# A change to a kernel

A Trainium2 kernel in raw Bass. Each change is traced through the code before it is run; then its result is given, and at the end why.

## The inputs

From the reference program:

~~~python
kernel_name = 'mk_adj_resnorm_d2_adj_r2_35a902'
_drawn_inputs = setup_inputs
def setup_inputs(seed: int=0):
    np.random.seed(seed)
    _w = jnp.asarray
    def _rec_inputs():
        import jax
        import jax.numpy as jnp
        _gk = jax.random.key(seed)
        x = 7.22e-05 + 1 * jax.random.normal(jax.random.fold_in(_gk, 1), (4096, 256), jnp.float32)
        _w = (1.0 + jnp.arange(4096, dtype=jnp.float32)) ** (-0.5)
        _w = _w / _w.mean()
        _pij = jnp.clip(0.00390625 * _w[:, None] * _w[None, :], 0.0, 1.0)
        _a = jax.random.uniform(jax.random.fold_in(_gk, 2), (4096, 4096)) < _pij
        _a = jnp.logical_or(_a, jnp.eye(4096, dtype=bool))
        _af = _a.astype(jnp.float32)
        _af = _af * jax.random.uniform(jax.random.fold_in(_gk, 3), (4096, 4096), jnp.float32, 0.05, 1)
        adj = _af
        return (x, adj)
    x, adj = _rec_inputs()
    def _L0_gnn_setup():
        import jax, jax.numpy as jnp
        import numpy as np
        N = 8192
        F_IN = 256
        F_OUT = 256
        key = jax.random.key(seed)
        k = jax.random.split(key, 6)
        h = jax.random.normal(k[0], (N, F_IN), dtype=jnp.float32)
        adj = jax.random.uniform(k[1], (N, N), dtype=jnp.float32)
        W_neigh = jax.random.normal(k[2], (F_OUT, F_IN), dtype=jnp.float32) * (1.0 / np.sqrt(F_IN))
        b_neigh = jax.random.normal(k[3], (F_OUT,), dtype=jnp.float32) * 0.01
        W_self = jax.random.normal(k[4], (F_OUT, F_IN), dtype=jnp.float32) * (1.0 / np.sqrt(F_IN))
        b_self = jax.random.normal(k[5], (F_OUT,), dtype=jnp.float32) * 0.01
        return {'h': h, 'adj': adj, 'W_neigh': W_neigh, 'b_neigh': b_neigh, 'W_self': W_self, 'b_self': b_self}
    _L0_gnn_all = _L0_gnn_setup()
    _L0_gnn_in = {k: v for k, v in _L0_gnn_all.items() if k in ('W_neigh', 'b_neigh', 'W_self', 'b_self')}
    del _L0_gnn_all
    def _L1_gnn_setup():
        import jax, jax.numpy as jnp
        import numpy as np
        N = 4096
        DIN = 256
        DOUT = 256
        key = jax.random.key(seed)
        k1, k2, k3 = jax.random.split(key, 3)
        x = jax.random.normal(k1, (N, DIN), dtype=jnp.float32)
        adj = jax.random.uniform(k2, (N, N), dtype=jnp.float32)
        W = jax.random.normal(k3, (DIN, DOUT), dtype=jnp.float32) * (1.0 / np.sqrt(DIN))
        b = jnp.zeros((DOUT,), dtype=jnp.float32)
        return {'x': x, 'adj': adj, 'W': W, 'b': b}
    _L1_gnn_all = _L1_gnn_setup()
    _L1_gnn_in = {k: v for k, v in _L1_gnn_all.items() if k in ('W', 'b')}
    del _L1_gnn_all
    return {'x': x, 'adj': adj, 'L0_gnn_W_neigh': _L0_gnn_in['W_neigh'], 'L0_gnn_b_neigh': _L0_gnn_in['b_neigh'], 'L0_gnn_W_self': _L0_gnn_in['W_self'], 'L0_gnn_b_self': _L0_gnn_in['b_self'], 'L1_gnn_W': _L1_gnn_in['W'], 'L1_gnn_b': _L1_gnn_in['b']}
def setup_inputs(seed=0):
    import zlib
    import numpy as np
    out = dict(_drawn_inputs(seed))
    spreads = {'L1_gnn_b': (0.0, 0.1)}
    factors = {'L0_gnn_b_neigh': 8.0, 'L0_gnn_b_self': 8.0}
    for name, (base, spread) in spreads.items():
        noise = np.random.default_rng([zlib.crc32(name.encode()), seed]).standard_normal(out[name].shape)
        drawn = base * np.exp(spread * noise) if base else spread * noise
        out[name] = jnp.asarray(drawn.astype(out[name].dtype))
    for name, factor in factors.items():
        out[name] = (out[name] * factor).astype(out[name].dtype)
    return out
~~~

## The kernel

This version passes the check below. Lines that stand in the diff are not repeated here, as marked.

~~~python
import numpy as np
import concourse.bass as bass
from concourse import mybir
from contextlib import ExitStack
N = 4096
F = 256
P = 128
FH = F // P
JT = N // P
IB = 512
NB = N // IB
TB = IB // P
UJ = 2
NU = JT // UJ
UW = UJ * IB
RING = 4
# ... lines 17 to 22 stand in the diff
def build(nc, x_nat, xt_in, adj_in, wn_in, bn_in, ws_in, bs_in, w1_in, b1_in, out):
    f32 = mybir.dt.float32
    f32r = mybir.dt.float32r
    ALU = mybir.AluOpType
    ACT = mybir.ActivationFunctionType
    ctx = ExitStack()
    with ctx:
        def sb(name, shape, dt=f32):
            return ctx.enter_context(nc.sbuf_tensor(name, shape, dt))
        def sem(name):
            return ctx.enter_context(nc.semaphore(name))
        x1_dram = nc.dram_tensor("x1_scratch", [NB, TB, P, F], f32, kind="Internal").ap()
        xs = sb("xs", [P, JT, 2, F], f32r)
        zs = sb("zs", [P, ZOWN, 2, F], f32r)
        raw = sb("raw", [P, RING, UW])
        hi = sb("hi", [P, RING, UW], f32r)
        lo = sb("lo", [P, RING, UW], f32r)
        acc = sb("acc", [P, 2, UW])
        st_hi = sb("st_hi", [P, FH, IB], f32r)
        st_lo = sb("st_lo", [P, FH, IB], f32r)
        xt = sb("xt_sb", [P, FH, IB])
        wn = sb("wn_sb", [P, 2, FH, F], f32r)
        ws = sb("ws_sb", [P, 2, FH, F], f32r)
        w1_hi, w1_lo = xs[:, TB], xs[:, TB + 1]
        res = sb("res", [P, TB, F])
        tt = sb("tt", [P, TB, F])
        bias0 = sb("bias0", [P, F])
        bias1 = sb("bias1", [P, F])
        bias_s = sb("bias_s", [P, F])
        ones = sb("ones", [P, 1])
        marks = sb("marks", [P, 3])
        root_in = sb("root_in", [P, 2 * TB])
        root = sb("root", [P, 2 * TB])
        inv_root = sb("inv_root", [P, 2 * TB])
        newton = sb("newton", [P, 2 * TB])
        rstd = inv_root[:, 0:TB]
        pos = sb("pos", [P, TB])
        rdeg = sb("rdeg", [P, TB])
        d_all = sb("d_all", [P, JT])
        d_cur = sb("d_cur", [P, TB])
        stats = sb("stats", [P, TB, 6])
        mv = sb("mv", [P, TB, 2])
        sums = sb("sums", [P, TB])
        nmean = sb("nmean", [P, TB])
        squares = sb("squares", [P, TB])
        nmr = sb("nmr", [P, TB])
# ... lines 69 to 75 stand in the diff
        tt_stored = sem("tt_stored")
        ones_set = sem("ones_set")
        xh_ready, xl_ready = sem("xh_ready"), sem("xl_ready")
        wh_ready, wl_ready = sem("wh_ready"), sem("wl_ready")
        xth_ready, xtl_ready = sem("xth_ready"), sem("xtl_ready")
        h_ready, l_ready, acc_done = sem("h_ready"), sem("l_ready"), sem("acc_done")
        acc_folded = sem("acc_folded")
        unit_done = sem("unit_done")
        sth_ready, stl_ready = sem("sth_ready"), sem("stl_ready")
        rs_summed, rs_copied = sem("rs_summed"), sem("rs_copied")
        tile_done, tile_read = sem("tile_done"), sem("tile_read")
        root_ready, root_taken = sem("root_ready"), sem("root_taken")
        mean_ready, squares_ready = sem("mean_ready"), sem("squares_ready")
        norm_ready = sem("norm_ready")
        x1_ready, zh_ready, z_ready = sem("x1_ready"), sem("zh_ready"), sem("z_ready")
        half_done, y_ready = sem("half_done"), sem("y_ready")
        dve_chain = sem("dve_chain")
        block = ctx.enter_context(nc.Block())
        def slot(u):
            return u % RING
        def is_last(e):
            return isinstance(e, int) and e == NB - 1
# ... lines 98 to 104 stand in the diff
            return (res, tt)[c % 2][:, :, :]
        def z_tile(t, e):
# ... lines 107 to 112 stand in the diff
            return (w1_lo if part else w1_hi)[:, k, :]
        def stationary(layer, part, jt, f):
            if layer == 0:
                return xs[:, jt, part, f * P:(f + 1) * P]
            src = zs[:, jt] if jt < ZOWN else xs[:, jt - ZOWN]
            return src[:, part, f * P:(f + 1) * P]
        def layers(eng, one_block, last_epilogue):
            for layer in range(2):
                one_block(layer, 0, 0, None if layer == 0 else (0, NB - 1))
                with eng.Fori(1, NB - 1, 2) as b:
                    one_block(layer, b, 1, (layer, b - 1))
                    one_block(layer, b + 1, 0, (layer, b))
                one_block(layer, NB - 1, 1, (layer, NB - 2))
            last_epilogue((1, NB - 1))
        @block.sync
# ... lines 128 to 146 stand in the diff
                sp.dma_start(xt[:, :, :], xt_in[b]).then_inc(xt_full, 16)
            def load_residual(layer, e):
                if layer == 1:
                    sp.wait_ge(tt_stored, (NB + 1) * 16)
                rows = x_nat[e] if layer == 0 else x1_dram[e].rearrange("t p f -> p t f")
                sp.dma_start(res[:, :, :], rows).then_inc(res_full, 16)
            def one_block(layer, b, parity, epi):
# ... lines 154 to 160 stand in the diff
                        else:
                            sp.wait_ge(l_ready, g0 + (u - RING + 1))
                        if layer == 0 or (is_first(b) and u < RING):
                            sp.wait_ge(acc_done, g0 + (u - RING + 1))
                    sp.dma_start(raw[:, slot(u), :], adj_in[b, u]).then_inc(raw_full[slot(u)], 16)
# ... lines 166 to 186 stand in the diff
        def _(pool):
            pool.memset(ones[:, :], 1.0).then_inc(ones_set, 1)
            pool.memset(marks[:, 0:1], 0.0).then_inc(tt_stored, 16)
        @block.scalar
        def _(act):
            def split_hi(dst, src):
                return act.activation(dst, src, ACT.Copy)
            def prologue(b, v):
                if v == xt_unit(b):
                    act.wait_ge(xt_full, (b + 1) * 16)
                    if not is_first(b):
                        act.wait_ge(tile_done, b * TB)
                    split_hi(st_hi[:, :, :], xt[:, :, :]).then_inc(xth_ready, 1)
            def before_unit(n, parity, v):
                if v == 3:
                    act.wait_ge(unit_done, (n + 1) * NU)
                    split_hi(st_hi[:, :, :], ps_main[parity][:, :, :]).then_inc(sth_ready, 1)
            def square_tiles(n, pair):
                act.wait_ge(mean_ready, n * 2 + (pair + 1))
                for t in (2 * pair, 2 * pair + 1):
                    act.activation(ps_epi[:, t, 0:F], tt[:, t, :], ACT.Square, bias=nmean[:, t:t + 1],
                                   accum_out=squares[:, t:t + 1]).then_inc(squares_ready, 1)
            def norm_tile(n, t):
                if t == 0:
                    act.wait_ge(norm_ready, n + 1)
                act.activation(tt[:, t, :], tt[:, t, :], ACT.Identity, bias=nmr[:, t:t + 1],
                               scale=rstd[:, t:t + 1]).then_inc(x1_ready, 1)
            def z_hi(n, e, t):
                act.wait_ge(x1_ready, n * TB + (t + 1))
                act.activation(z_tile(t, e)[:, 0, 0, :], tt[:, t, :], ACT.Copy,
                               scale=d_cur[:, t:t + 1]).then_inc(zh_ready, 1)
            def after_unit(layer, e, v):
                n = e + layer * NB
                if v in (8, 10):
                    square_tiles(n, v // 2 - 4)
                if v == 11:
                    act.wait_ge(root_ready, n + 1)
                    m = 2 * TB if layer == 0 else TB
                    act.activation(root[:, 0:m], root_in[:, 0:m], ACT.Sqrt).then_inc(root_taken, 1)
                if v == 13:
                    norm_tile(n, 0)
                    norm_tile(n, 1)
                    if layer == 0:
                        z_hi(n, e, 0)
                if v == 14:
                    norm_tile(n, 2)
                    norm_tile(n, 3)
                    if layer == 0:
                        z_hi(n, e, 1)
                if v == 15:
                    if layer == 0:
                        z_hi(n, e, 2)
                        z_hi(n, e, 3)
                    act.wait_ge(x1_ready, (n + 1) * TB)
                    dst = (x1_dram if layer == 0 else out)[e]
                    act.dma_start(dst.rearrange("t p f -> p t f"), tt[:, :, :]).then_inc(tt_stored, 16)
            def one_block(layer, b, parity, epi):
                g0 = b * NU + layer * NB * NU
# ... lines 245 to 259 stand in the diff
                            split_hi(ws[:, 0], xt[:, :, F:2 * F]).then_inc(wh_ready, 1)
                    else:
                        before_unit(epi[1] + epi[0] * NB, 1 - parity, u)
                        if layer == 1 and is_first(b) and u == 6:
                            act.wait_ge(w1_full, 16)
                            split_hi(w1_hi, xt[:, :, 0:F]).then_inc(wh_ready, 1)
                    if layer == 0:
                        prologue(b, u)
                    if epi is None and u < WHOLE:
                        continue
                    act.wait_ge(raw_full[slot(u)], (k0 + (u // RING + 1)) * 16)
                    if not (epi is None and u < RING):
                        act.wait_ge(unit_done, g0 + (u - RING + 1))
                    split_hi(hi[:, slot(u), :], raw[:, slot(u), :]).then_inc(h_ready, 1)
# ... lines 274 to 291 stand in the diff
        LINKS = (2 + 2 * TB + 4, 1 + TB + 4)
        @block.vector
        def _(dve):
            links = [0, 0]
            def link(ins):
                links[0] += 1
                return ins.then_inc(dve_chain, 1)
            def linked(but=0):
                dve.wait_ge(dve_chain, links[1] + links[0] - but)
            def split_lo(dst, src, hi_part):
                return dve.tensor_tensor(dst, src, hi_part.bitcast(f32), ALU.subtract)
            def prologue(b, v, p):
                if (v, p) == (xt_unit(b), 1):
                    dve.wait_ge(xth_ready, b + 1)
                    split_lo(st_lo[:, :, :], xt[:, :, :], st_hi[:, :, :]).then_inc(xtl_ready, 1)
            def begin(layer, e):
                links[0], links[1] = 0, e * LINKS[layer] + (NB * LINKS[0] if layer else 0)
            def degrees(e, p):
                sums_of_rows = ps_epi[:, TB - 1, 0:TB]
                if p == 0:
                    dve.wait_ge(rs_summed, e + 1)
                    link(dve.tensor_scalar(rdeg[:, :], sums_of_rows, EPS_DEG, None, ALU.add))
                if p == 1:
                    dve.tensor_scalar(pos[:, :], sums_of_rows, 0.0, None, ALU.is_gt)
                    linked()
                    link(dve.reciprocal(rdeg[:, :], rdeg[:, :]))
                if p == 2:
                    dve.tensor_scalar(root_in[:, TB:2 * TB], sums_of_rows, TINY, None, ALU.max)\
                       .then_inc(rs_copied, 1)
            def scale_product(layer, n, t):
                dve.wait_ge(tile_done, n * TB + (t + 1))
                if t == 0:
                    dve.wait_ge(tt_stored, (n + 1) * 16)
                    linked()
                ins = dve.scalar_tensor_tensor(
                    out=tt[:, t, :], in0=ps_epi[:, t, 0:F], scalar=(rdeg, d_cur)[layer][:, t:t + 1],
                    in1=(bias0, bias1)[layer][:, :], op0=ALU.mult, op1=ALU.add)
                if layer == 0:
                    link(ins)
                else:
                    ins.then_inc(tile_read, 1)
            def add_self(n, t):
                linked()
                dve.tensor_tensor(tt[:, t, :], ps_epi[:, t, F:2 * F], tt[:, t, :], ALU.add)\
                   .then_inc(tile_read, 1)
            def add_residual(n, t):
                if t == 0:
                    dve.wait_ge(res_full, (n + 1) * 16)
                dve.wait_ge(tile_read, n * TB + (t + 1))
                link(dve.scalar_tensor_tensor(out=tt[:, t, :], in0=tt[:, t, :], scalar=0.0, in1=res[:, t, :],
                                              op0=ALU.max, op1=ALU.add, accum_out=sums[:, t:t + 1]))
            def negate_means(pair):
                linked()
                at = slice(2 * pair, 2 * pair + 2)
                dve.tensor_scalar(nmean[:, at], sums[:, at], -1.0 / F, None, ALU.mult).then_inc(mean_ready, 1)
            def root_argument(n):
                dve.wait_ge(squares_ready, (n + 1) * TB)
                dve.tensor_scalar(root_in[:, 0:TB], squares[:, :], 1.0 / F, EPS_NORM, ALU.mult, ALU.add)\
                   .then_inc(root_ready, 1)
            def newton_step(layer, n, step):
                m = 2 * TB if layer == 0 else TB
                r, q, a = inv_root[:, 0:m], newton[:, 0:m], root_in[:, 0:m]
                if step == 0:
                    dve.wait_ge(root_taken, n + 1)
                    link(dve.reciprocal(r, root[:, 0:m]))
                if step == 1:
                    linked()
                    link(dve.scalar_tensor_tensor(out=q, in0=a, scalar=-0.5, in1=r, op0=ALU.mult, op1=ALU.mult))
                if step == 2:
                    linked()
                    link(dve.tensor_tensor(q, q, r, ALU.mult))
                if step == 3:
                    linked()
                    link(dve.scalar_tensor_tensor(out=r, in0=q, scalar=1.5, in1=r, op0=ALU.add, op1=ALU.mult))
            def norm_scales(layer, e):
                linked()
                if layer == 0:
                    r_sum = inv_root[:, TB:2 * TB]
                    dve.tensor_tensor(d_cur[:, :], r_sum, pos[:, :], ALU.mult)
                    dve.tensor_tensor(d_all[:, bass.ds(e * TB, TB)], r_sum, pos[:, :], ALU.mult)
                dve.tensor_tensor(nmr[:, :], nmean[:, :], rstd, ALU.mult).then_inc(norm_ready, 1)
            def z_lo(n, e, t):
                dve.wait_ge(zh_ready, n * TB + (t + 1))
                z = z_tile(t, e)
                dve.scalar_tensor_tensor(out=z[:, 0, 1, :], in0=tt[:, t, :], scalar=d_cur[:, t:t + 1],
                                         in1=z[:, 0, 0, :].bitcast(f32), op0=ALU.mult,
                                         op1=ALU.subtract).then_inc(z_ready, 1)
            def epilogue(layer, e, parity, v, p):
                n = e + layer * NB
                if (v, p) == (0, 0):
                    begin(layer, e)
                if (v, p) == (0, 1) and layer == 0:
                    dve.wait_ge(acc_done, (e + 1) * NU)
                    a = acc[:, parity, :]
                    dve.tensor_tensor(a[:, 0:IB], a[:, 0:IB], a[:, IB:UW], ALU.add).then_inc(acc_folded, 1)
                if (v, p) == (3, 0):
                    dve.wait_ge(sth_ready, n + 1)
                    split_lo(st_lo[:, :, :], ps_main[parity][:, :, :], st_hi[:, :, :]).then_inc(stl_ready, 1)
                if v == 4 and layer == 0:
                    degrees(e, p)
                if (v, p) == (4, 0) and layer == 1:
                    link(dve.tensor_copy(d_cur[:, :], d_all[:, bass.ds(e * TB, TB)]))
                if 5 <= v < 5 + TB:
                    if p == 0:
                        scale_product(layer, n, v - 5)
                    if p == 1 and layer == 0:
                        add_self(n, v - 5)
                    if p == 2:
                        add_residual(n, v - 5)
                if v in (7, 9) and p == 1:
                    negate_means((v - 7) // 2)
                if (v, p) == (11, 0):
                    root_argument(n)
                if (v, p) == (11, 2):
                    newton_step(layer, n, 0)
                if v == 12:
                    newton_step(layer, n, p + 1)
                if (v, p) == (13, 0):
                    norm_scales(layer, e)
                if v == 15 and layer == 0:
                    z_lo(n, e, p)
                    if p == 2:
                        z_lo(n, e, 3)
            def one_block(layer, b, parity, epi):
                g0 = b * NU + layer * NB * NU
                def place(u, p):
                    if epi is not None:
                        epilogue(*epi, 1 - parity, u, p)
                    if layer == 0:
# ... lines 421 to 432 stand in the diff
                        if u == 15:
                            dve.wait_ge(bias_full, 48)
                            dve.tensor_tensor(bias0[:, :], bias0[:, :], bias_s[:, :], ALU.add)
                    elif layer == 1 and is_first(b) and u == 6:
                        dve.wait_ge(wh_ready, 3)
# ... lines 438 to 443 stand in the diff
                        split_lo(lo[:, slot(u), :], raw[:, slot(u), :], hi[:, slot(u), :]).then_inc(l_ready, 1)
                    place(u, 1)
                    if layer == 0:
                        a = acc[:, parity, :]
                        if u == 1:
                            dve.tensor_tensor(a, raw[:, slot(0), :], raw[:, slot(1), :], ALU.add)\
                               .then_inc(acc_done, 2)
                        if u > 1:
                            dve.wait_ge(acc_done, g0 + u)
                            dve.tensor_tensor(a, a, raw[:, slot(u), :], ALU.add).then_inc(acc_done, 1)
                    place(u, 2)
                assert epi is None or links[0] == LINKS[epi[0]], links
            def last_epilogue(epi):
                layer, e = epi
# ... lines 458 to 489 stand in the diff
        def _(pe):
            def product(ps, rows, weight):
                passes = [(st_hi, 0), (st_hi, 1), (st_lo, 0)]
                for k in range(FH):
                    for q, (st, part) in enumerate(passes):
                        last = pe.matmul(ps, st[:, k, rows], weight(part, k),
                                         start=(k == 0 and q == 0), stop=(k == FH - 1 and q == 2))
                return last
            def prologue(b, u):
                t = u - xt_unit(b)
                if 0 <= t < TB:
                    if t == 0:
                        pe.wait_ge(wl_ready, 2)
                        pe.wait_ge(xtl_ready, b + 1)
                    product(ps_epi[:, t, F:2 * F], slice(t * P, (t + 1) * P), lambda part, k: ws[:, part, k, :])
            def epilogue(layer, e, parity, u):
                n = e + layer * NB
                if u == 0 and layer == 0:
                    pe.wait_ge(acc_folded, e + 1)
                    pe.wait_ge(ones_set, 1)
                    for t in range(TB):
                        last = pe.matmul(ps_epi[:, TB - 1, t:t + 1], acc[:, parity, t * P:(t + 1) * P],
                                         ones[:, :], start=True, stop=True)
                    last.then_inc(rs_summed, 1)
                if 1 <= u < 1 + TB:
                    t = u - 1
                    if t == 0:
                        pe.wait_ge(stl_ready, n + 1)
                    if t == TB - 1 and layer == 0:
                        pe.wait_ge(rs_copied, e + 1)
                    product(ps_epi[:, t, 0:F], slice(t * P, (t + 1) * P),
                            lambda part, k: moving_weight(layer, part, k)).then_inc(tile_done, 1)
# ... lines 522 to 571 stand in the diff
    from concourse.bass_utils import run_bass_kernel_spmd
    as_np = np.asarray
    x, adj = as_np(x), as_np(adj)
    def contraction_rows(w):
        return np.ascontiguousarray(w.reshape(FH, P, F).transpose(1, 0, 2))
    arrays = {
        "x_nat": np.ascontiguousarray(x.reshape(NB, TB, P, F).transpose(0, 2, 1, 3)),
        "xt": np.ascontiguousarray(x.T.reshape(FH, P, NB, IB).transpose(2, 1, 0, 3)),
        "adj_t": np.ascontiguousarray(adj.T.reshape(NU, UJ, P, NB, IB).transpose(3, 0, 2, 1, 4))
                   .reshape(NB, NU, P, UW),
        "wn": contraction_rows(as_np(L0_gnn_W_neigh).T),
        "bn": as_np(L0_gnn_b_neigh),
        "ws": contraction_rows(as_np(L0_gnn_W_self).T),
        "bs": as_np(L0_gnn_b_self),
        "w1": contraction_rows(as_np(L1_gnn_W)),
        "b1": as_np(L1_gnn_b),
    }
    nc = bacc.Bacc("TRN2", target_bir_lowering=False, num_devices=1)
    args = [nc.dram_tensor(name, a.shape, mybir.dt.from_np(a.dtype), kind="ExternalInput").ap()
            for name, a in arrays.items()]
    out = nc.dram_tensor("out", (NB, TB, P, F), mybir.dt.float32, kind="ExternalOutput").ap()
    build(nc, *args, out)
    r = run_bass_kernel_spmd(nc, [arrays], core_ids=[0])
    return r.results[0]["out"].reshape(N, F)
~~~

## The check

Each version is built for the chip and then run in the instruction-level simulator with its race detector on. The run must end, and the outputs must be finite and agree with the reference within bounds. A version can fail by a data race, a semaphore race, a deadlock, NaN or inf, wrong values, a read of memory that it has not written, or a refusal by the build. The simulator fills memory that was never written with NaN and refuses most reads of bytes that still belong to an earlier tile. The race detector takes semaphore waits and drains, with what follows from them, as order. Queue order serves between TensorE's matmuls and transposes, except in the row-tile case below; on another engine it does not order a compute instruction's write after an earlier compute instruction's read, whatever the distance. It also counts as data races, when nothing orders them, two engines on one PSUM bank and 32-partition quadrant, reads included; two matmuls from different row tiles of one tiling mode into one bank and quadrant; and two Pool instructions in which different Q7 cores both read or both write the same 16 partitions, the cores being counted from each operand's start partition. A wait on an engine's compute instruction covers its earlier compute instructions. Most reads of SBUF or PSUM bytes last written under another tensor's name are refused, padding included.

## Change 1, to the kernel above

~~~diff
--- before.py
+++ after.py
@@ -17,6 +17,10 @@
 XC = 4
 WHOLE = XC // UJ
 ZOWN = JT - TB
+HB = IB // 2
+HT = TB // 2
+TAIL = NU - RING
+WARM = 7
 EPS_DEG = 1e-5
 EPS_NORM = 1e-5
 TINY = 1e-35
@@ -69,7 +73,10 @@
         ps_main = [ctx.enter_context(nc.psum_tensor(f"ps_main{i}", [P, FH, IB], f32)) for i in range(2)]
         ps_epi = ctx.enter_context(nc.psum_tensor("ps_epi", [P, TB, 2 * F], f32))
         raw_full = [sem(f"raw_full{s}") for s in range(RING)]
-        x_first_full = [sem(f"x_first_full{u}") for u in range(WHOLE)]
+        raw_head = sem("raw_head")
+        x_first_full = [sem(f"x_first_full{i}") for i in range(3)]
+        warm_set = sem("warm_set")
+        part_ready, whole_ready = sem("part_ready"), sem("whole_ready")
         x_full = [sem(f"x_full{s}") for s in range(2)]
         wn_full, ws_full, w1_full, bias_full = sem("wn_full"), sem("ws_full"), sem("w1_full"), sem("bias_full")
         xt_full, res_full = sem("xt_full"), sem("res_full")
@@ -98,7 +105,7 @@
         def is_first(b):
             return isinstance(b, int) and b == 0
         def xt_unit(b):
-            return 10 if is_first(b) else 9
+            return 11 if is_first(b) else 9
         def x_stage(c):
             if c == 0:
                 return acc[:, 1, :].rearrange("p (t f) -> p t f", t=XC)
@@ -107,6 +114,10 @@
             if is_last(e):
                 return xs[:, t:t + 1]
             return zs[:, bass.ds(e * TB + t, 1)]
+        def partial(f):
+            return xt[:, f, 0:HB]
+        def whole(f):
+            return xt[:, f, HB:IB]
         def moving_weight(layer, part, k):
             if layer == 0:
                 return wn[:, part, k, :]
@@ -128,19 +139,17 @@
         def _(sp):
             def load_x(c):
                 if c >= 3:
-                    sp.wait_ge(xl_ready, c - 1)
+                    sp.wait_ge(xl_ready, c - 2)
                 sp.dma_start(x_stage(c), x_nat[c]).then_inc(x_full[c % 2], 16)
-            def load_x_first(half):
-                at = slice(half * UJ, (half + 1) * UJ)
-                sp.dma_start(x_stage(0)[:, at, :], x_nat[0, :, at, :]).then_inc(x_first_full[half], 16)
             def load_weights():
                 sp.dma_start(xt[:, :, 0:F], wn_in).then_inc(wn_full, 16)
                 sp.dma_start(xt[:, :, F:2 * F], ws_in).then_inc(ws_full, 16)
+            def load_biases():
                 for dst, src in ((bias0, bn_in), (bias_s, bs_in), (bias1, b1_in)):
                     sp.dma_start(dst[:, :], src.rearrange("(a n) -> a n", a=1).to_broadcast([P, F]))\
                       .then_inc(bias_full, 16)
             def load_xt(b, u):
-                if u != (8 if is_first(b) else 3):
+                if u != (11 if is_first(b) else 3):
                     return
                 if is_first(b):
                     sp.wait_ge(wl_ready, 2)
@@ -154,7 +163,9 @@
                 g0 = b * NU + layer * NB * NU
                 for u in range(NU):
                     if epi is None and u == 0:
-                        load_x_first(0)
+                        sp.dma_start(raw[:, 0, 0:IB], adj_in[0, 0, :, 0:IB]).then_inc(raw_head, 16)
+                        sp.dma_start(raw[:, 0, IB:UW], adj_in[0, 0, :, IB:UW]).then_inc(raw_full[0], 16)
+                        continue
                     if not (epi is None and u < RING):
                         if epi is None and u - RING < WHOLE:
                             sp.wait_ge(unit_done, u - RING + 1)
@@ -166,21 +177,23 @@
                     if layer == 0:
                         load_xt(b, u)
                     if epi is None:
-                        if u == 0:
-                            load_x_first(1)
-                        elif u % 2 == 1 and u < NU - 1:
+                        if u % 2 == 1 and u < NU - 1:
                             load_x((u + 1) // 2)
-                        if u == 4:
+                        if u == 8:
                             load_weights()
+                        if u == 12:
+                            load_biases()
                     elif u == 2:
                         load_residual(*epi)
                         if layer == 1 and is_first(b):
                             sp.dma_start(xt[:, :, 0:F], w1_in).then_inc(w1_full, 16)
             def last_epilogue(epi):
                 load_residual(*epi)
-                for t in range(TB // 2):
-                    sp.wait_ge(y_ready, t + 1)
+                for t in range(HT):
+                    sp.wait_ge(x1_ready, (2 * NB - 1) * TB + t + 1)
                     sp.dma_start(out[NB - 1, t], tt[:, t, :]).then_inc(tt_stored, 16)
+                sp.wait_ge(y_ready, 1)
+                sp.dma_start(out[NB - 1, HT], tt[:, HT, :]).then_inc(tt_stored, 16)
                 sp.wait_ge(tt_stored, (2 * NB + TB) * 16)
             layers(sp, one_block, last_epilogue)
         @block.gpsimd
@@ -245,15 +258,15 @@
                 k0 = b * (NU // RING) + layer * NB * (NU // RING)
                 for u in range(NU):
                     if epi is None:
-                        if u % 2 == 0:
+                        if u % 2 == 0 and u > 0:
                             c = u // 2
-                            if c == 0:
-                                for full in x_first_full:
-                                    act.wait_ge(full, 16)
-                            else:
-                                act.wait_ge(x_full[c % 2], 16 * ((c + 1) // 2))
+                            act.wait_ge(x_full[c % 2], 16 * ((c + 1) // 2))
                             split_hi(xs[:, c * XC:(c + 1) * XC, 0, :], x_stage(c)).then_inc(xh_ready, 1)
-                        if u == 7:
+                        if u == NU - 1:
+                            for full in x_first_full:
+                                act.wait_ge(full, 16)
+                            split_hi(xs[:, 0:XC, 0, :], x_stage(0)).then_inc(xh_ready, 1)
+                        if u == 8:
                             act.wait_ge(wn_full, 16)
                             split_hi(wn[:, 0], xt[:, :, 0:F]).then_inc(wh_ready, 1)
                             act.wait_ge(ws_full, 16)
@@ -274,18 +287,37 @@
                     if epi is not None:
                         after_unit(*epi, u)
             def last_epilogue(epi):
-                for f in range(FH):
+                def stationary_hi(f):
                     act.wait_ge(half_done, f + 1)
-                    split_hi(st_hi[:, f, :], ps_main[1][:, f, :]).then_inc(sth_ready, 1)
-                act.wait_ge(root_ready, 2 * NB)
-                act.activation(root[:, 0:TB], root_in[:, 0:TB], ACT.Sqrt).then_inc(root_taken, 1)
-                act.wait_ge(norm_ready, 2 * NB)
-                for t in range(TB // 2, TB):
+                    split_hi(st_hi[:, f, 0:HB], ps_main[1][:, f, 0:HB]).then_inc(sth_ready, 1)
+                def keep_partial(f):
+                    act.activation(partial(f), ps_main[1][:, f, HB:IB], ACT.Copy).then_inc(part_ready, 1)
+                def stationary_hi_late(f):
+                    act.wait_ge(whole_ready, f + 1)
+                    split_hi(st_hi[:, f, HB:IB], whole(f)).then_inc(sth_ready, 1)
+                def square_root(h):
+                    act.wait_ge(root_ready, 2 * NB + h)
+                    at = slice(h * HT, (h + 1) * HT)
+                    act.activation(root[:, at], root_in[:, at], ACT.Sqrt).then_inc(root_taken, 1)
+                def normalise(h, t):
+                    act.wait_ge(norm_ready, 2 * NB + h)
                     act.activation(tt[:, t, :], tt[:, t, :], ACT.Identity, bias=nmr[:, t:t + 1],
                                    scale=rstd[:, t:t + 1]).then_inc(x1_ready, 1)
-                for i, t in enumerate(range(TB // 2, TB)):
-                    act.wait_ge(x1_ready, (2 * NB - 1) * TB + i + 1)
-                    act.dma_start(out[NB - 1, t], tt[:, t, :]).then_inc(tt_stored, 16)
+                stationary_hi(0)
+                stationary_hi(1)
+                keep_partial(0)
+                keep_partial(1)
+                square_root(0)
+                stationary_hi_late(0)
+                stationary_hi_late(1)
+                normalise(0, 0)
+                normalise(0, 1)
+                square_root(1)
+                normalise(1, TB - 1)
+                act.wait_ge(x1_ready, (2 * NB - 1) * TB + HT + 1)
+                act.dma_start(out[NB - 1, TB - 1], tt[:, TB - 1, :]).then_inc(tt_stored, 16)
+            for i, at in enumerate((slice(0, 1), slice(1, 2), slice(2, XC))):
+                act.dma_start(x_stage(0)[:, at, :], x_nat[0, :, at, :]).then_inc(x_first_full[i], 16)
             act.wait_ge(ones_set, 1)
             act.activation(marks[:, 1:2], ones[:, :], ACT.Copy).then_inc(h_ready, WHOLE)
             layers(act, one_block, last_epilogue)
@@ -421,12 +453,15 @@
                         prologue(b, u, p)
                 for u in range(NU):
                     if epi is None:
-                        if u % 2 == 0:
+                        if u % 2 == 0 and u > 0:
                             c = u // 2
                             at = slice(c * XC, (c + 1) * XC)
-                            dve.wait_ge(xh_ready, c + 1)
+                            dve.wait_ge(xh_ready, c)
                             split_lo(xs[:, at, 1, :], x_stage(c), xs[:, at, 0, :]).then_inc(xl_ready, 1)
-                        if u == 7:
+                        if u == NU - 1:
+                            dve.wait_ge(xh_ready, JT // XC)
+                            split_lo(xs[:, 0:XC, 1, :], x_stage(0), xs[:, 0:XC, 0, :]).then_inc(xl_ready, 1)
+                        if u == 8:
                             for i, (w, cols) in enumerate(((wn, slice(0, F)), (ws, slice(F, 2 * F)))):
                                 dve.wait_ge(wh_ready, i + 1)
                                 split_lo(w[:, 1], xt[:, :, cols], w[:, 0]).then_inc(wl_ready, 1)
@@ -438,6 +473,8 @@
                         split_lo(w1_lo, xt[:, :, 0:F], w1_hi).then_inc(wl_ready, 1)
                     place(u, 0)
                     if epi is None and u < WHOLE:
+                        if u == 0:
+                            dve.wait_ge(raw_head, 16)
                         dve.wait_ge(raw_full[slot(u)], 16)
                     else:
                         dve.wait_ge(h_ready, g0 + (u + 1))
@@ -458,32 +495,61 @@
                 n = e + layer * NB
                 begin(layer, e)
                 link(dve.tensor_copy(d_cur[:, :], d_all[:, e * TB:(e + 1) * TB]))
-                for f in range(FH):
+                def stationary_lo(f):
                     dve.wait_ge(sth_ready, n + 1 + f)
-                    split_lo(st_lo[:, f, :], ps_main[1][:, f, :], st_hi[:, f, :]).then_inc(stl_ready, 1)
-                for t in range(TB + 2):
-                    if t < TB:
-                        scale_product(layer, n, t)
-                    if 1 <= t <= TB:
-                        add_residual(n, t - 1)
-                    if t >= 2:
-                        linked(but=1)
-                        link(dve.bn_stats(stats[:, t - 2, :], tt[:, t - 2, :]))
-                linked()
-                for t in range(TB):
-                    last = dve.bn_aggr(mv[:, t, :], stats[:, t, :])
-                link(last)
-                linked()
-                dve.tensor_scalar(root_in[:, 0:TB], mv[:, :, 1], EPS_NORM, None, ALU.add).then_inc(root_ready, 1)
-                for step in range(4):
-                    newton_step(layer, n, step)
-                linked()
-                dve.scalar_tensor_tensor(out=nmr[:, :], in0=mv[:, :, 0], scalar=-1.0, in1=rstd,
-                                         op0=ALU.mult, op1=ALU.mult).then_inc(norm_ready, 1)
-                dve.wait_ge(norm_ready, 2 * NB)
-                for t in range(TB // 2):
-                    dve.tensor_scalar(tt[:, t, :], tt[:, t, :], rstd[:, t:t + 1], nmr[:, t:t + 1],
-                                      ALU.mult, ALU.add).then_inc(y_ready, 1)
+                    split_lo(st_lo[:, f, 0:HB], ps_main[1][:, f, 0:HB], st_hi[:, f, 0:HB]).then_inc(stl_ready, 1)
+                def add_partial(f):
+                    dve.wait_ge(part_ready, f + 1)
+                    dve.wait_ge(half_done, FH + f + 1)
+                    dve.tensor_tensor(whole(f), ps_main[0][:, f, 0:HB], partial(f), ALU.add).then_inc(whole_ready, 1)
+                def stationary_lo_late(f):
+                    dve.wait_ge(sth_ready, n + 1 + FH + f)
+                    split_lo(st_lo[:, f, HB:IB], whole(f), st_hi[:, f, HB:IB]).then_inc(stl_ready, 1)
+                def statistics(t):
+                    linked(but=1 if t % HT == 0 else 0)
+                    link(dve.bn_stats(stats[:, t, :], tt[:, t, :]))
+                def rows(h):
+                    t = h * HT
+                    scale_product(layer, n, t)
+                    scale_product(layer, n, t + 1)
+                    add_residual(n, t)
+                    add_residual(n, t + 1)
+                    statistics(t)
+                    statistics(t + 1)
+                    linked()
+                    dve.bn_aggr(mv[:, t, :], stats[:, t, :])
+                    link(dve.bn_aggr(mv[:, t + 1, :], stats[:, t + 1, :]))
+                    linked()
+                    at = slice(t, t + HT)
+                    dve.tensor_scalar(root_in[:, at], mv[:, at, 1], EPS_NORM, None, ALU.add).then_inc(root_ready, 1)
+                def scales(h):
+                    at = slice(h * HT, (h + 1) * HT)
+                    r, q, a = inv_root[:, at], newton[:, at], root_in[:, at]
+                    dve.wait_ge(root_taken, 2 * NB + h)
+                    link(dve.reciprocal(r, root[:, at]))
+                    linked()
+                    link(dve.scalar_tensor_tensor(out=q, in0=a, scalar=-0.5, in1=r, op0=ALU.mult, op1=ALU.mult))
+                    linked()
+                    link(dve.tensor_tensor(q, q, r, ALU.mult))
+                    linked()
+                    link(dve.scalar_tensor_tensor(out=r, in0=q, scalar=1.5, in1=r, op0=ALU.add, op1=ALU.mult))
+                    linked()
+                    dve.scalar_tensor_tensor(out=nmr[:, at], in0=mv[:, at, 0], scalar=-1.0, in1=r,
+                                             op0=ALU.mult, op1=ALU.mult).then_inc(norm_ready, 1)
+                stationary_lo(0)
+                stationary_lo(1)
+                rows(0)
+                add_partial(0)
+                stationary_lo_late(0)
+                scales(0)
+                add_partial(1)
+                stationary_lo_late(1)
+                rows(1)
+                scales(1)
+                dve.wait_ge(norm_ready, 2 * NB + 1)
+                dve.tensor_scalar(tt[:, HT, :], tt[:, HT, :], rstd[:, HT:HT + 1], nmr[:, HT:HT + 1],
+                                  ALU.mult, ALU.add).then_inc(y_ready, 1)
+            dve.memset(xs[:, JT - 1, :, :].bitcast(f32), 0.0).then_inc(warm_set, 1)
             dve.memset(marks[:, 2:3], 0.0).then_inc(l_ready, WHOLE)
             layers(dve, one_block, last_epilogue)
         @block.tensor
@@ -522,50 +588,85 @@
             def one_block(layer, b, parity, epi):
                 g0 = b * NU + layer * NB * NU
                 ps = ps_main[parity]
-                for u in range(NU):
+                ends = layer == 1 and is_last(b)
+                if epi is None:
+                    pe.wait_ge(warm_set, 1)
+                    for _ in range(WARM):
+                        pe.matmul(ps_main[1][:, 0, :], xs[:, JT - 1, 0, 0:P], xs[:, JT - 1, :, :].rearrange("p a f -> p (a f)"),
+                                  start=True, stop=True)
+                elif layer == 0:
+                    pe.wait_ge(xl_ready, JT // XC)
+                for u in range(TAIL if ends else NU):
                     if epi is None and u < WHOLE:
-                        pe.wait_ge(x_first_full[u], 16)
-                        pe.wait_ge(raw_full[slot(u)], 16)
-                        for f, q in [(f, q) for f in range(FH) for q in range(UJ)]:
+                        for q, f in [(q, f) for q in range(UJ) for f in range(FH)]:
+                            if f == 0:
+                                if u == 0:
+                                    pe.wait_ge(x_first_full[q], 16)
+                                    pe.wait_ge(raw_full[0] if q else raw_head, 16)
+                                elif q == 0:
+                                    pe.wait_ge(x_first_full[2], 16)
+                                    pe.wait_ge(raw_full[slot(u)], 16)
                             jt = u * UJ + q
                             last = pe.matmul(ps[:, f, :], x_stage(0)[:, jt, f * P:(f + 1) * P],
                                              raw[:, slot(u), q * IB:(q + 1) * IB], start=(jt == 0), stop=False)
                         last.then_inc(unit_done, 1)
                         continue
                     if epi is None and u % 2 == 0:
-                        pe.wait_ge(xl_ready, u // 2 + 1)
+                        pe.wait_ge(xl_ready, u // 2)
                     if layer == 1 and epi[0] == 0:
                         pe.wait_ge(z_ready, UJ * (u + 1))
                     if layer == 1 and epi[0] == 1 and u == 0:
                         pe.wait_ge(wl_ready, 3)
                     pe.wait_ge(l_ready, g0 + (u + 1))
-                    ends = layer == 1 and is_last(b) and u == NU - 1
                     for f, q in [(f, q) for f in range(FH) for q in range(UJ)]:
                         jt = u * UJ + q
                         cols = slice(q * IB, (q + 1) * IB)
                         for i, (part, mov) in enumerate(((0, hi), (0, lo), (1, hi))):
                             last = pe.matmul(ps[:, f, :], stationary(layer, part, jt, f), mov[:, slot(u), cols],
                                              start=(jt == 0 and i == 0), stop=(jt == JT - 1 and i == 2))
-                        if ends and q == UJ - 1:
-                            last.then_inc(half_done, 1)
-                    if not ends:
-                        last.then_inc(unit_done, 1)
+                    last.then_inc(unit_done, 1)
                     if epi is not None:
                         epilogue(*epi, 1 - parity, u)
                     if layer == 0:
                         prologue(b, u)
             def last_epilogue(epi):
                 n = 2 * NB - 1
-                passes = [(st_hi, 0), (st_hi, 1), (st_lo, 0)]
-                for k in range(FH):
-                    pe.wait_ge(stl_ready, n + 1 + k)
-                    for t in range(TB):
-                        for q, (st, part) in enumerate(passes):
+                g0 = n * NU
+                def half_unit(h, f, u):
+                    if (h, f) == (0, 0):
+                        pe.wait_ge(z_ready, UJ * (u + 1))
+                        pe.wait_ge(l_ready, g0 + (u + 1))
+                    for q in range(UJ):
+                        jt = u * UJ + q
+                        cols = slice(q * IB + h * HB, q * IB + (h + 1) * HB)
+                        for i, (part, mov) in enumerate(((0, hi), (0, lo), (1, hi))):
+                            last = pe.matmul(ps_main[1 - h][:, f, 0:HB], stationary(1, part, jt, f),
+                                             mov[:, slot(u), cols], start=(h == 1 and jt == TAIL * UJ and i == 0),
+                                             stop=(jt == JT - 1 and i == 2))
+                    if u == NU - 1:
+                        last.then_inc(half_done, 1)
+                def half_product(h, k):
+                    pe.wait_ge(stl_ready, n + 1 + h * FH + k)
+                    for t in range(h * HT, (h + 1) * HT):
+                        for q, (st, part) in enumerate(((st_hi, 0), (st_hi, 1), (st_lo, 0))):
                             last = pe.matmul(ps_epi[:, t, 0:F], st[:, k, t * P:(t + 1) * P],
                                              moving_weight(1, part, k),
                                              start=(k == 0 and q == 0), stop=(k == FH - 1 and q == 2))
                         if k == FH - 1:
                             last.then_inc(tile_done, 1)
+                for f in range(FH):
+                    for u in range(TAIL, NU):
+                        half_unit(0, f, u)
+                half_unit(1, 0, TAIL)
+                half_unit(1, 0, TAIL + 1)
+                half_product(0, 0)
+                half_product(0, 1)
+                half_unit(1, 0, TAIL + 2)
+                half_unit(1, 0, TAIL + 3)
+                for u in range(TAIL, NU):
+                    half_unit(1, 1, u)
+                half_product(1, 0)
+                half_product(1, 1)
             layers(pe, one_block, last_epilogue)
 def kernel(x, adj, L0_gnn_W_neigh, L0_gnn_b_neigh, L0_gnn_W_self, L0_gnn_b_self, L1_gnn_W, L1_gnn_b):
     import concourse.bacc as bacc
~~~

### Trace

1. Hunks in order.
- Constants: HB=256, HT=2, TAIL=12, WARM=7.
- New semaphores raw_head, three x_first_full, warm_set, part_ready, whole_ready.
- xt_unit(first) 10→11; `partial`/`whole` are halves of xt.
- SP: load_x wait c-2; first raw unit split in two; weights at u=8, xt at u=11, biases at u=12; final stores.
- ACT: x chunk 0 loaded from its queue and split at u=15; weights split at u=8; new last epilogue.
- DVE: matching xh/xl counts; raw_head wait; new last epilogue; memset of xs[:,31].
- PE: warm matmuls into ps_main[1] f=0; the last block stops at u=12 and half units go to ps_main[1] and ps_main[0].

2. Staging counts. Chunks 1..7 raise xh_ready and xl_ready to c; chunk 0 gives 8.
- `load_x(3)` waits xl_ready≥1: chunk 1 has left its stage. PE at u=2 waits `xl_ready, 1`, chunk 1 (jt 4,5); at u=14 it waits 7.
- Block 1 waits `JT // XC`=8.
- Is acc[:,1] (x_stage(0)) overwritten early? DVE writes it at block 1, u=1. Before that DVE waits h_ready 17, whose ACT producer follows the chunk-0 split and the unit_done waits. DVE's own read of x_stage(0) raises xl_ready 8. PE waits for that only at block 1, and ACT's h_ready 18 waits unit_done≥14, still block 0.
- So the DVE write `tensor_tensor(a, raw0, raw1)` into acc[:,1] follows DVE's own read `split_lo(xs[:,0:XC,1,:], x_stage(0), ...)` on the same queue. The check says queue order does not order a write after a read. This needs a wait on that read or on a later DVE instruction, or an explicit drain.

3. Search for that wait. After the chunk-0 split at u=15 DVE runs split_lo(lo) (l_ready 16), then `wait_ge(acc_done, 15)` and the add (acc_done 16). In block 1, u=0, `epilogue` at (0,1) runs `dve.wait_ge(acc_done, (e + 1) * NU)`=16. That waits on the u=15 add, issued after the chunk-0 read. A wait on an engine's compute instruction covers its earlier compute instructions, so the write at u=1 is ordered. ACT's read of x_stage(0) is covered by DVE's `xh_ready, 8`.

4. First-block xt path; is there a cycle? SP issues raw u=8, then load_weights. ACT and DVE split at u=8 before their own raw work; wl_ready reaches 2.
- SP at u=11 issues raw 11 (l_ready≥8), waits wl_ready 2, loads xt. ACT prologue at u=11 waits xt_full; DVE follows at (11,1); PE runs t=0..3 at u=11..14. No cycle.
- Biases go out at u=12; DVE waits `bias_full, 48` at u=15. SP u=12 needs only l_ready 9.
- res as an x stage: last chunks are read before l_ready values SP waits for ahead of `load_residual`.

5. Warm-up. DVE memsets xs[:,31] through an f32 view; PE waits warm_set. The moving operand is 2×256=512 columns, one bank.
- ACT overwrites xs[:,28:32,0] at u=14, after u=13 waited unit_done≥10, covering the warm matmuls. DVE's part-1 write follows xh_ready 7.
- ps_main[1] is restarted at block 1, jt=0, in PE queue order.
- f32r operand from an f32-view write: the Trainium skill does not say how the build treats this. It stays open, with no printed line against it.

6. raw_head. DVE waits raw_head and raw_full[0] at u=0 before the acc add at u=1. raw_full[0] still receives one 16 per unit. PE q=0 waits x_first_full[0] and raw_head; q=1 waits [1] and raw_full[0]; u=1 waits [2]. start=(jt==0) fires once per bank, f=0 and f=1 being separate 2 KiB banks.

7. Last block, unit_done. PE now stops at 240+12=252. ACT u=15 waits g0+12=252. Met. before_unit(14) needs 240. Slots 0..3 hold units 12..15 and are never rewritten.
- z_ready wait UJ*(u+1) ≤32 was met long before.
- PE epilogue of block 14 runs at u=1..4 by the printed lines, inside u<12.

8. Half units. h=0 accumulates into ps_main[1][:,f,0:256] without start, bits set by u<12; half_done 1,2. Columns 256:512 keep the partial. h=1 starts a group in ps_main[0] bank f at jt=24; ps_main[0] was read at v=3, covered by `stl_ready, 15` in PE's epilogue. half_done 3,4. half_product targets ps_epi banks t, separate tensors.

9. PSUM readers of ps_main[1]. n=15; sth_ready stands at 15.
- ACT `stationary_hi(0)` reads bank f=0, sth 16. `stationary_hi(1)` waits half_done 2, reads bank f=1, sth 17.
- DVE `stationary_lo(0)` waits sth≥16 and reads `ps_main[1][:, 0, 0:HB]`.
- ACT then issues `keep_partial(0)`: `act.activation(partial(f), ps_main[1][:, f, HB:IB], ...)`, with no wait. Columns 256:512 at fp32 are bytes 1024..2047 of the same bank, all 128 partitions.
- Is DVE's read ordered before it? ACT's waits up to there are half_done 1 and 2, plus earlier-block waits. half_done 2 comes from `half_unit(0,1,15)`; PE's waits before it are z_ready and l_ready, not stl_ready. `half_product(0,0)` waits stl 16 only afterwards. No path from stationary_lo(0) reaches keep_partial(0).
- The reverse? DVE waits only sth 16, raised before keep_partial(0). No path either.
- f=1 is the same: DVE waits sth 17 and reads bank 1 while keep_partial(1) reads it. part_ready is waited only later, in add_partial.
The Trainium skill, "PSUM — Partial Sum Buffer", states that ScalarE and VectorE reads on one bank and quadrant collide even at disjoint columns, and the check counts it as a data race. Two engines read one bank, unordered, on every schedule.

10. Remaining tail, briefly.
- Semaphores: root_ready 16,17, root_taken 16,17, norm_ready 16,17; sth 18,19 match `n + 1 + FH + f`; stl 18,19 match h=1.
- Order: rows(0) needs tile_done 62 from half_product(0,1); add_partial(0) needs half_done 3; ACT square_root(0) needs root_ready 16; no cycle found.
- xt writes by keep_partial: DVE's w1 read is far earlier, covered through wl_ready 3 and unit_done.
- `linked(but=1)` at t=0 covers add_residual(t); t=1 waits all.
- x1_ready: 60 before; 61,62 for tiles 0,1; 63 for tile 3. tt_stored ends 16·16+4·16=320=(16+4)·16.
- ACT's late st_hi[:,f,256:512] writes avoid the columns PE reads for h=0.

11. Weighing. The opening block closes on printed waits, apart from the open f32r question in step 5. The fault certain on every schedule is `keep_partial(0)` against `stationary_lo(0)` on bank 0 of ps_main[1], repeated on bank 1. The forecast is a data race by PSUM bank conflict in the last epilogue.

Verdict before the run: it fails with a data race (chance of passing: 6 in 100).

### Result

The version failed with a data race.

~~~text
PsumBankConflict: PSUM bank conflict (core 0): Activation READ(ps_main1) and the earlier DVE READ(ps_main1) both use PSUM bank 2, partitions 0-31, and nothing orders them: the earlier instruction is DVE instruction #780 and engine Activation is only synchronized with DVE instructions through #778.
Prior Instruction I-2963 : DVE TensorTensor wait:S[sth_ready]>=16 out=[dt.float32r@st_lo_set:[[1024, 128], [1, 256]]] in=[dt.float32@ps_main1_set:[[1024, 128], [1, 256]], dt.float32@st_hi_set:[[1024, 128], [1, 256]]] op=AluOpType.subtract  update:S[stl_ready]++1
Current Instruction I-1760 : ACT Activation out=[dt.float32@xt_sb_set:[[1024, 128], [1, 256]]] in=[dt.float32@ps_main1_set+256:[[1024, 128], [1, 256]], 0, 1, 0] func=ActivationFunctionType.Copy  update:S[part_ready]++1
~~~

## Trying a fix

Step 9 found it: I-1760, waiting on nothing, is `keep_partial(0)`; I-2963, raising `stl_ready`, is `stationary_lo(0)`. Activation is synchronized through DVE #778, short of #780. A wait on `stl_ready` for 16 + f orders both halves, because f = 1 repeats the fault.

~~~diff
--- before.py
+++ after.py
@@ -292,4 +292,5 @@
                     split_hi(st_hi[:, f, 0:HB], ps_main[1][:, f, 0:HB]).then_inc(sth_ready, 1)
                 def keep_partial(f):
+                    act.wait_ge(stl_ready, 2 * NB + f)
                     act.activation(partial(f), ps_main[1][:, f, HB:IB], ACT.Copy).then_inc(part_ready, 1)
                 def stationary_hi_late(f):
~~~

Fifteen earlier epilogues leave `stl_ready` at 15; `stationary_lo(0)` and `stationary_lo(1)` raise it to 16 and 17, so each copy follows the DVE read of its bank. Both need only `sth_ready` 16 and 17, raised by ACT before `keep_partial(0)`, so no cycle arises. Later increments come from the same DVE queue. The remaining risk is a second fault later in the new tail or wrong values; the recounted tail makes a pass likely. Chance of passing: 85 in 100.

The patched version passed the check.

The simulator's pass, not run on a chip, confirms that the two `stl_ready` waits order both copies and that the rest of the tail holds. The patch cures the fault and keeps the whole change. It gives up the overlap of each copy with DVE's read of its bank, which the rule forbids. The f = 1 wait was not tested alone, so its need rests on the code. The reverse order, in which `stationary_lo(f)` would wait on `part_ready` for f + 1, was not tried.

## Why change 1 failed

The rule that decides the case is that two engines may not use one PSUM bank and quadrant unordered, reads included. It comes from the check and from the Trainium skill's "PSUM — Partial Sum Buffer". Before the change, ACT read each bank once in this epilogue, and DVE's `sth_ready` wait followed that read.

A chip would be harmed whenever the reads overlap in time: that page gives status 1004 and wrong data for colliding readers (not run here).

The trace in hindsight. Step 9 decided it, for both values of f.

Step 4 is false in "SP u=12 needs only l_ready 9": in layer 0 SP also runs `sp.wait_ge(acc_done, g0 + (u - RING + 1))`, so it needs `acc_done` 9 too.

Step 5's doubt about the f32-view memset feeding an f32r operand is settled for the build and the simulator, since the patched version passed with those lines untouched. On a chip it is not run.

To carry over. When a change adds a read or a write of PSUM, map it to its 2 KiB bank and 32-partition quadrants; other columns of the same bank do not set it apart. Then find an order, by semaphore waits or drains, between the new access and every access of another engine to that bank and quadrant, reads included, in one direction or the other.
